# Transformer block: group norm, rotary attention and GELU MLP, two batches

A Trainium2 kernel in raw Bass, and a series of changes to it. Each change is traced through the code, then its result is given.

The kernel runs a transformer block for two batches of 512 tokens with 192 channels: a group norm, a LayerNorm, rotary attention with 12 heads, and a second LayerNorm with a GELU MLP. One list, `STEPS`, made of `HEAD`, the slots of `schedule()` and `TAIL`, is walked by every engine; ACT and DVE take some kinds of step a few slots later through `order()`. PE computes the attention scores twice, in `max` steps for the row maxima and, starting eleven slots later, in `exp` steps, which add the negated maximum before ACT exponentiates into the ring `probs` and `pv` multiplies by the values. `banks()` assigns the eight PSUM banks, and each bank's `filled` count and each kind's `read` count order PE against the engines that empty the bank. SP moves query and key groups through a DRAM scratch tensor into `q_st` and `k_st`, counted by `scr_ok` and `st_ok`.

## The inputs

The reference program's inputs, by name, type and shape:

~~~text
x: float32 [2, 16, 32, 192]
L0_conv_wq: float32 [192, 192]
L0_conv_bq: float32 [192]
L0_conv_wk: float32 [192, 192]
L0_conv_bk: float32 [192]
L0_conv_wv: float32 [192, 192]
L0_conv_bv: float32 [192]
L0_conv_wo: float32 [192, 192]
L0_conv_bo: float32 [192]
L0_conv_attn_biases: float32 [12, 2]
L0_conv_ln1_g: float32 [192]
L0_conv_ln1_b: float32 [192]
L0_conv_ln3_g: float32 [192]
L0_conv_ln3_b: float32 [192]
L0_conv_w1: float32 [192, 768]
L0_conv_b1: float32 [768]
L0_conv_w2: float32 [768, 192]
L0_conv_b2: float32 [192]
~~~

## The kernel

This version passes the check below. Parts that the changes do not touch are left out, as marked.

~~~python
import concourse.bass as bass
from concourse import mybir
from contextlib import ExitStack
fp32 = mybir.dt.float32
fp32r = mybir.dt.float32r
int32 = mybir.dt.int32
ALU = mybir.AluOpType
ACT = mybir.ActivationFunctionType
AX = mybir.AxisListType
P = 128
B, C, S, D = 2, 16, 32, 192
T = C * S
NT = T // P
NH, HD = 12, 16
F = 768
NF = F // P
GROUPS, GW = 32, D // 32
GJ = 4
NG = NH // GJ
EPS = 1e-5
KA, KB = P, D - P
DQK = 2 * D
ROW_BIAS, ROWS = 64, 100
HALF = 64
DATA = 3 * HD
NP = NH // 2
VW = 32
COL = {}
_at = 0
for _name, _n in (("ident", P), ("cos", NT * 4), ("sin", NT * 4), ("nsin", NT * 4), ("g1", 2), ("c1", 2), ("g3", 2),
                  ("c3", 2), ("b1", NF), ("bv", 2), ("qscale", 1), ("low", 1), ("ca", 1), ("cb", 1),
                  ("ab0", NH), ("ab1", NH)):
    COL[_name] = (_at, _at + _n)
    _at += _n
NSMALL = _at
NW = 3 * D + D + F
NWS = 3 * D + F
NROW = 2 * D + D + D
NPROB = 12
PER = 2 * NT
STEPS_B = NH * NT // 2
EXP_LAG = 11
WORK_BANKS, EXP_BANKS, MAX_BANKS = (0, 1), (2, 3, 4), (5, 6, 7)
HEAD = (
    ("sum", 0, 0), ("gn", 0, 0), ("centre", 0, 0), ("sum", 0, 1), ("wsplit", 0, 0),
    ("var", 0, 0), ("swap", 0, 0), ("scale", 0, 0), ("stats1", 0, 0), ("gn", 0, 1),
    ("stats1", 0, 1), ("swap", 0, 1), ("stats1", 0, 2), ("stats1", 0, 3), ("wbias", 0, 0),
    ("z1", 0, 0), ("z1", 0, 1), ("z1", 0, 2), ("sum", 1, 0), ("warm", 0, 0),
# ... lines 49 to 54 left out
FILL = (
# ... lines 56 to 73 left out
TAIL = (
    ("up", 0, 0), ("tr_o", 1, 2), ("up", 0, 1), ("up", 0, 2), ("tr_attn", 1, 0),
    ("tr_attn", 1, 1), ("up", 0, 3), ("out", 1, 0), ("out", 1, 1), ("up", 0, 4),
    ("stats3", 1, 0), ("stats3", 1, 1), ("stats3", 1, 2), ("stats3", 1, 3), ("z3", 1, 0),
    ("z3", 1, 1), ("up", 0, 5), ("z3", 1, 2), ("z3", 1, 3), ("down", 0, 0),
    ("norm3", 1, 0), ("down", 0, 1), ("norm3", 1, 1), ("up", 1, 0), ("low3", 1, 0),
    ("up", 1, 1), ("up", 1, 2), ("up", 1, 3), ("low3", 1, 1), ("up", 1, 4),
    ("up", 1, 5), ("down", 1, 0), ("down", 1, 1),
)
MAXROW_AT, PV_AT, TR_O_AT = 1, 2, (5, 5, 5, 5, 5)
def schedule():
    slots = {}
    def put(k, *steps):
        slots.setdefault(k, []).extend(steps)
    for k in range(B * STEPS_B):
        put(k, ("max", *divmod(k, STEPS_B)))
    for k in range(B * STEPS_B):
        b, u = divmod(k, STEPS_B)
        put(EXP_LAG + k, ("exp", b, u))
    for k in range(B * STEPS_B):
        b, u = divmod(k, STEPS_B)
        if u % PER == PER - 1:
            put(k, ("split", b, u // PER))
            put(k + MAXROW_AT, ("maxrow", b, u // PER))
        if u % 2:
            put(EXP_LAG + k + PV_AT, ("pv", b, u // 2))
        if u % PER == PER - 1 and k < B * STEPS_B - 1:
            put(EXP_LAG + k + TR_O_AT[k // PER], ("tr_o", b, u // PER))
    for k, step in FILL:
        put(k, step)
    return [(k, step) for k in sorted(slots) for step in slots[k]]
SLOTS = schedule()
MAX_WITH = {divmod(k - EXP_LAG, STEPS_B): divmod(k, STEPS_B) for k in range(EXP_LAG, B * STEPS_B)}
SPLIT = set(MAX_WITH.values())
MIDDLE = [step for _, step in SLOTS]
STEPS = [*HEAD, *MIDDLE, *TAIL]
GROUP_LIST = [(b, g) for b in range(B) for g in range(NG)]
FILLING = ("direct", "wbias", "gn", "norm1", "norm3", "proj", "tr_qk", "stack", "maxrow", "pv", "tr_o", "tr_attn", "out",
           "up", "down")
def banks():
    bank, turn, before, last, given = {}, {}, {}, {}, {}
    free, n = tuple(range(8)), 0
    after_max = STEPS.index(("max", B - 1, STEPS_B - 1))
    for at, step in enumerate(STEPS):
        kind, b, i = step
        if step == MIDDLE[0]:
            free = WORK_BANKS + EXP_BANKS
            given |= {k: last.get(k) for k in MAX_BANKS}
        elif step == ("exp", 0, 0):
            free = WORK_BANKS
            given |= {k: last.get(k) for k in EXP_BANKS}
        elif at == after_max + 1:
            free = free + MAX_BANKS
        elif step == TAIL[0]:
            free = tuple(range(8))
        if kind not in FILLING:
            continue
        if kind == "pv" and i % NT:
            for table in (bank, turn):
                table[step] = table[(kind, b, i - 1)]
            continue
        if kind == "pv":
            group = NG * b + i // NT
            k = WORK_BANKS[group % 2]
            free = WORK_BANKS[(group + 1) % 2:][:1] + tuple(f for f in free if f not in WORK_BANKS)
        else:
            k = free[n % len(free)]
            n += 1
        bank[step] = k
        before[step] = last.get(k)
        turn[step] = turn[last[k]] + 1 if k in last else 1
        last[k] = step
    return bank, turn, before, given, set(STEPS[after_max:])
BANK, TURN, BEFORE, GIVEN, AFTER_MAX = banks()
LATER = {"act": {"proj": 1, "norm1": 1, "tr_qk": 1, "maxrow": 0, "pv": 0, "tr_attn": 1, "norm3": 1, "stack": 1},
         "dve": {"tr_qk": 1, "low1": 1, "low3": 2, "tr_o": 1, "out": 1}}
SLOT_OF = {step: k for k, step in SLOTS}
NEXT = {before: step for step, before in BEFORE.items()}
def order(engine):
    def at(slot_step):
        slot, step = slot_step
        product = (step[0].replace("low", "norm"), *step[1:])
        limit = SLOT_OF.get(NEXT.get(product), slot + 5)
        later = LATER[engine].get(step[0], 0) + (step[0] == "proj" and step[2] >= NT)
        return max(slot, min(slot + later, limit))
    return [*HEAD, *(step for _, step in sorted(SLOTS, key=at)), *TAIL]
NTH = {}
# ... lines 161 to 167 left out
def build(nc, x, small, wa, wb, w2, rows, keyrows, table, out):
    ctx = ExitStack()
    with ctx:
        def sb(name, shape, dt=fp32):
            return ctx.enter_context(nc.sbuf_tensor(name, shape, dt))
        def sem(name):
            return ctx.enter_context(nc.semaphore(name))
        def view(ap, *dims):
            return bass.AP(tensor=ap.tensor, offset=ap.offset, ap=[list(ap.ap[0]), *[list(d) for d in dims]])
# ... lines 177 to 210 left out
        o_sb = base_sb
        b1_sb = sb("b1_sb", [P, NF])
        bv_sb = sb("bv_sb", [P, 2])
        bias_p = sb("bias_p", [2 * 32, DQK], fp32r)
        share = sb("share", [2 * 32, P], fp32r)
        sq = sb("sq", [P, GROUPS])
        rec = sb("rec", [P, NT, GJ])
        spare = qk_sb[:, :, :, :].rearrange("p t h d -> p (t h d)").rearrange("p (a t c) -> p a t c", a=2, t=NT)
        attn, flat = spare[:, 0], spare[:, 1]
        hid_sb = sb("hid_sb", [P, NF, T])
        cos_t, sin_t, turned, turned2 = (hid_sb[:, k] for k in range(4))
        swapped = [n3[2][:, P * j:P * (j + 1)] for j in range(4)]
        bias_s = sb("bias_s", [2 * 32, P], fp32r)
        scaled = view(hid_sb[:, NF // 2], [F, 2], [1, F])
        sel = n3[0:2]
        stat_g = sb("stat_g", [P, 2, GROUPS])
        stat = sb("stat", [P, NT, 6])
        mv = sb("mv", [P, NT, 2])
        newton = sb("newton", [P, 2, GROUPS])
        rstd = sb("rstd", [P, NT])
        shift = sb("shift", [P, 2, NT])
        pool_v = sb("pool_v", [P, GROUPS])
        half = sb("half", [P, GROUPS])
# ... lines 234 to 236 left out
        ps = [ctx.enter_context(nc.psum_tensor(f"bank{i}", [P, T], fp32))[:, :] for i in range(8)]
        scr = nc.dram_tensor("qk_scratch", (B, NG, 2 * GJ, 4 * HD, T), fp32, kind="Internal").ap()
# ... lines 239 to 312 left out
        def wait_read(eng, step):
            kind, b, n = step
            if kind == "gn":
                eng.wait_ge((centred, vars_ok)[n], (2, 1)[n] * (b + 1))
            elif kind == "stack":
                eng.wait_ge((stacked_q, stacked_k)[n % 2], n // 2 + 1)
            else:
                eng.wait_ge(read[kind], NTH[step])
        def wait_filled(eng, step):
            eng.wait_ge(filled[BANK[step]], TURN[step])
        def col(name, rows_=slice(None)):
            return small_sb[rows_, COL[name][0]:COL[name][1]]
        def work(step):
            return ps[BANK[step]]
        WRITES = 64
        def halves(i):
            return slice(HALF * i, HALF * (i + 1))
        FIRST = (P, 0)
        ROPES = ([(0, 0), (0, 1), (0, 2), (1, 3)], [(0, 3), (1, 0), (1, 1), (1, 2)])
        def rope(eng, e, b, n):
# ... lines 333 to 347 left out
            eng.tensor_tensor(partner[:, :, 1, :], low, view(col("sin")[:, at], [0, heads], [1, 4]), ALU.mult)\
               .then_inc(rot_ok[e], 1)
            eng.wait_ge(rot_ok[e], 3 * (times + 1))
            eng.tensor_tensor(both, own, partner, ALU.add).then_inc(rope_ok[n], 1)
        def wait_stacks(eng, b, p):
            g = p // 2
            if b == 0 and g == 0:
                eng.wait_ge(stacked_q, p + 1)
                eng.wait_ge(stacked_k, p + 1)
                return
            eng.wait_ge(st_ok[g], 64 * (b + (g > 0)))
            eng.wait_ge(st_const[b], 32)
            if b:
                eng.wait_ge(bias_rows[b], 32)
        def wait_pv(eng, i):
            g, t = divmod(i // GJ, NT)
            if t == NT - 1:
                wait_filled(eng, ("pv", g // NG, NT * (g % NG) + t))
            else:
                eng.wait_ge(pv_used, (NT - 1) * g + t + 1)
        PIECES = ((0, 3 * D, 0, col("g1")), (4 * D, 4 * D + F, 3 * D, col("g3")))
        def scale(eng, b):
            eng.wait_ge(squared, 2 * (b + 1))
            if b:
                eng.wait_ge(rstd_ok, 2)
            yv = view(y_sb[:, b], [D, NT], [GW, GROUPS], [1, GW])
            eng.tensor_tensor(yv, yv, view(stat_g[:, 1, :], [0, NT], [1, GROUPS], [0, GW]), ALU.mult)\
               .then_inc(gn_ok, 1)
        @block.sync
        def _(sp):
            tokens = "b (v c) s d -> b (c s) v d"
            xv, ov = x.rearrange(tokens, v=NT), out.rearrange(tokens, v=NT)
            for half_ in range(2):
                tiles = slice(2 * half_, 2 * half_ + 2)
                sp.dma_start(x_sb[:, 0, tiles], xv[0][:, tiles]).then_inc(x_in[half_], 16)
            sp.dma_start(wa_sb[:], wa).then_inc(wa_in, 16)
            for half_ in range(2):
                sp.dma_start(wb_sb[KB * half_:KB * (half_ + 1), :], wb).then_inc(wb_in, 16)
            sp.dma_start(rows_sb[:], rows.partition_broadcast(P)).then_inc(rows_in, 16)
            sp.dma_start(view(cos_t, [1, 2 * T]), table).then_inc(table_in, 16)
            sp.dma_start(x_sb[:, 1], xv[1]).then_inc(x_in[2], 16)
            sp.wait_ge(zero_ok, 1)
            for i in range(2):
                sp.dma_start(base_sb[HALF * i + DATA:HALF * (i + 1), :], keyrows[0:C, :]).then_inc(key_in, 16)
            sp.dma_start(w2_sb[:], w2).then_inc(w2_in, 16)
            def constant_rows(b, first):
                for i in range(2):
                    rows_ = slice(HALF * i + DATA, HALF * (i + 1))
                    sp.dma_start(q_st[rows_, b, first:, :].bitcast(fp32), view(base_sb[rows_, :], [0, NP - first], [1, T]))\
                        .then_inc(st_const[b], 16)
            sp.wait_ge(key_in, 32)
            constant_rows(0, 2)
            def load_group(b, g):
                sp.wait_ge(scr_ok[g], WRITES * (b + (g > 0)))
                if b == 0:
                    sp.wait_ge(bias_rows[0], NP - 2)
                for st, at, first in ((q_st, 0, 0), (k_st, GJ, 1)):
                    for i in range(2):
                        src = scr[b, g, at + i:at + GJ:2, HD * first:HD * (first + 3), :].rearrange("h r t -> r h t")
                        sp.dma_start(st[HALF * i:HALF * i + DATA, b, 2 * g:2 * g + 2, :].bitcast(fp32), src)\
                            .then_inc(st_ok[g], 16)
            for step in STEPS:
                kind, b, n = step
                if kind == "tr_qk" and (b or n):
                    if b and n == 0:
                        wait_filled(sp, ("stack", 0, GJ - 1))
                        constant_rows(1, 0)
                        sp.wait_ge(bias_rows[0], NP - 2)
                        for i in range(2):
                            rows_ = slice(HALF * i + DATA, HALF * (i + 1))
                            sp.dma_start(k_st[rows_, 1].bitcast(fp32), k_st[rows_, 0].bitcast(fp32)).then_inc(bias_rows[1], 16)
                    blocks = scr[b, n].rearrange("h (k r) t -> h k r t", k=4)
                    sp.wait_ge(h_ok, NG * b + n + 1)
                    for k in (1, 2):
                        sp.dma_start(blocks[:, k], qk_h[:, n, :].bitcast(fp32)).then_inc(scr_ok[n], 16)
                    sp.wait_ge(l_ok, NG * b + n + 1)
                    for k in range(2):
                        sp.dma_start(blocks[GJ * k:GJ * (k + 1), 3 * k], qk_l[halves(k), n, :].bitcast(fp32)).then_inc(scr_ok[n], 16)
                    load_group(b, n)
                if kind == "down":
                    sp.wait_ge(out_ok, 2 * b + n + 1)
                    sp.dma_start(ov[b][:, 2 * n:2 * n + 2], y_out[:, 2 * n:2 * n + 2, :]).then_inc(stored, 16)
            sp.wait_ge(stored, 16 * 2 * B)
        @block.gpsimd
        def _(pool):
# ... lines 433 to 436 left out
            pool.memset(half[:], -0.5).then_inc(eps_ok, 1)
            pool.memset(negmax_p[:].bitcast(fp32), 0.0).then_inc(neg_ok, 1)
            def weights_low(which):
                lo, hi, at, gain = PIECES[which]
                chunks = ((wa_sb, wa_h, wa_l), (wb_sb, wb_h, wb_l))
                for c, (w, high, dst) in enumerate(chunks):
                    pool.wait_ge(*((wa_in, 16), (wb_in, 32))[c])
                    if which:
                        pool.wait_ge(wl_ok[0], c + 1)
                        pool.wait_ge(direct_ok, 3)
                    pool.tensor_scalar(scaled[:, c, 0:hi - lo], w[:, lo:hi], gain[:, c:c + 1], None, ALU.mult)\
                        .then_inc(w_scaled, 1)
                for c, (w, high, dst) in enumerate(chunks):
                    pool.wait_ge(w_scaled, 2 * which + c + 1)
                    pool.wait_ge(wh_ok[which], c + 1)
                    pool.tensor_tensor(dst[:, at:at + hi - lo], scaled[:, c, 0:hi - lo],
                                       high[:, at:at + hi - lo].bitcast(fp32), ALU.subtract).then_inc(wl_ok[which], 1)
            def selections():
                for part in range(2):
                    pool.memset(sel[part][:].bitcast(fp32), 0.0).then_inc(sel_ok, 1)
                pool.wait_ge(sel_ok, 2)
                for n in range(GJ):
                    jj, is_k = divmod(n, 2)
                    for part, at, times in ((0, HD * (1 - is_k), 2), (1, 2 * HD * is_k, 1)):
                        dst = view(sel[part][:, P * n + at:], [HALF, 2], [HD, times], [1, HD])
                        src = view(col("ident")[:, HALF * is_k + 2 * HD * jj:], [HD, 2], [0, times], [1, HD])
                        pool.tensor_copy(dst, src).then_inc(sel_ok, 1)
            def constants():
                pool.tensor_copy(ident_r[:], col("ident")).then_inc(ident_ok, 1)
                pool.wait_ge(key_in, 32)
                pool.tensor_copy(base_r, base_sb[:]).then_inc(base_ok, 1)
                pool.wait_ge(pairs_ok, 1)
                for jj in range(2):
                    pool.tensor_scalar(k_one[:, jj, :], col("ident"), 0.0, pair_rows[:, jj:jj + 1], ALU.mult, ALU.add)\
                        .then_inc(one_ok, 1)
            def bias_rows_of_keys():
                pool.wait_ge(coef_ok, 1)
                for p in range(2, NP):
                    pool.tensor_scalar(k_st[:, 0, p, :], base_sb[:], coef[:, 1, p:p + 1], coef[:, 3, p:p + 1],
                                       ALU.mult, ALU.add).then_inc(bias_rows[0], 1)
            rstds = 0
            def rsqrt(dst, var, n):
                v = pool_v[:, 0:n]
                pool.tensor_scalar(v, var, EPS, None, ALU.add).then_inc(pool_v_ok, 1)
                pool.wait_ge(pool_v_ok, rstds + 1)
                pool.tensor_tensor(dst, v, half[:, 0:n], ALU.pow).then_inc(rstd_ok, 1)
                pool.wait_ge(rstd_ok, rstds + 1)
            pool.wait_ge(small_in, 16)
            pool.wait_ge(eps_ok, 1)
            for step in STEPS:
                kind, b, n = step
                if step == ("var", 1, 0):
                    pool.wait_ge(vars_ok, b + 1)
                    rsqrt(stat_g[:, 1, :], stat_g[:, 0, :], GROUPS)
                    rstds += 1
                if step == ("scale", 1, 0):
                    scale(pool, b)
                if step == ("wsplit", 0, 1):
                    weights_low(1)
                if step == ("wsplit", 0, 0):
                    weights_low(0)
# ... lines 498 to 504 left out
                if kind in ("stats1", "stats3") and n == NT - 1:
                    pool.wait_ge(stats_ok, b + 1 + (B if kind == "stats3" else 0))
                    rsqrt(rstd[:], mv[:, :, 1], NT)
                    rstds += 1
# ... lines 509 to 512 left out
                if kind == "residual":
# ... lines 514 to 516 left out
                    b2r = view(rows_sb[:, NROW - D:NROW], [0, NT], [1, D])
                    pool.tensor_tensor(x_sb[:, b], x_sb[:, b], b2r, ALU.add).then_inc(xb2_ok, 1)
                    pool.wait_ge(z_ok, NT * (b + 1))
                    pool.wait_ge(wbias_ok, 4)
# ... lines 521 to 527 left out
        def _(act):
            act.dma_start(small_sb[:], small).then_inc(small_in, 16)
            def weights_high(which, c):
                lo, hi, at, gain = PIECES[which]
                w, dst = ((wa_sb, wa_h), (wb_sb, wb_h))[c]
                act.activation(dst[:, at:at + hi - lo], w[:, lo:hi], ACT.Copy, scale=gain[:, c:c + 1])\
                   .then_inc(wh_ok[which], 1)
# ... lines 535 to 538 left out
            for step in order("act"):
# ... lines 540 to 610 left out
                if kind == "maxrow":
                    wait_filled(act, step)
                    if NTH[step] > 2:
                        act.wait_ge(exp_filled, GJ * NT * (NTH[step] - 2))
                    act.activation(q_max[:, (NTH[step] - 1) % 2, :], work(step), ACT.Copy).then_inc(mrow_ok, 1)
                if kind == "exp":
                    for _ in range(2):
                        if exps >= NPROB:
                            wait_pv(act, exps - NPROB)
                        act.wait_ge(exp_filled, exps + 1)
                        act.activation(probs[:, exps % NPROB, :], ps[EXP_BANKS[exps % len(EXP_BANKS)]], ACT.Exp)\
                           .then_inc(exp_ok, 1)
                        exps += 1
                if kind == "pv" and n % NT == NT - 1:
                    wait_filled(act, step)
                    if NTH[step] > 1:
                        wait_filled(act, ("tr_o", *GROUP_LIST[NTH[step] - 2]))
                    act.wait_ge(st_const[0], 32)
                    act.wait_ge(st_const[1], 32)
                    act.wait_ge(base_ok, 1)
                    act.wait_ge(bias_rows[0], NP - 2)
                    act.activation(o_sb[:], work(step), ACT.Copy).then_inc(o_ok, 1)
                if kind == "tr_attn":
                    wait_filled(act, step)
                    if b:
                        wait_filled(act, ("out", 0, 1))
                    m, dst = ((KA, at_a), (KB, at_b))[n]
                    act.wait_ge(wl_ok[0], 2)
                    act.wait_ge(wbias_ok, 4)
                    act.activation(dst, work(step)[0:m, :], ACT.Copy).then_inc(at_ok, 1)
                if kind == "up":
                    wait_filled(act, step)
                    act.wait_ge(wbias_ok, 4)
                    if b:
                        wait_filled(act, ("down", 0, 1))
                    else:
                        act.wait_ge(h_ok, 1)
                    act.activation(hid_sb[:, n, :], work(step), ACT.Gelu, bias=b1_sb[:, n:n + 1]).then_inc(hid_ok, 1)
        @block.tensor
        def _(pe):
            ident = col("ident")
            def turn(step, src, m, ok=None, count=0):
                for t in range(NT):
                    if ok is rope_ok:
                        pe.wait_ge(rope_ok[t], count + 1)
                    elif ok is not None:
                        pe.wait_ge(ok, count + t + 1)
                    mm = pe.transpose(work(step)[0:m, P * t:P * (t + 1)], src(t), ident)
                return mm
            def contract(dst, left, right, more=False):
                pairs = ((0, 0), (0, 1), (1, 0), (2, 2), (2, 3))
                for k, (i, j) in enumerate(pairs):
                    mm = pe.matmul(dst, left(i), right(j), start=(k == 0), stop=(k == len(pairs) - 1 and not more))
                return mm
            def weights(lo, hi):
                return lambda j: (wa_h, wa_l, wb_h, wb_l)[j][:, lo:hi]
            def tile(t):
                return slice(P * t, P * (t + 1))
            pe.wait_ge(const_ok, 1)
            maxs = exps = 0
            taken_back = []
            def wait_max_bank(i=0):
                bank = MAX_BANKS[(maxs + i) % len(MAX_BANKS)]
                if maxs + i >= len(MAX_BANKS):
                    pe.wait_ge(max_ok, maxs + i + 1 - len(MAX_BANKS))
                elif GIVEN[bank]:
                    wait_read(pe, GIVEN[bank])
            def wait_exp_bank(i):
                bank = EXP_BANKS[(exps + i) % len(EXP_BANKS)]
                if exps + i >= len(EXP_BANKS):
                    pe.wait_ge(exp_ok, exps + i + 1 - len(EXP_BANKS))
                elif GIVEN[bank]:
                    wait_read(pe, GIVEN[bank])
            def exp_bank(i):
                return ps[EXP_BANKS[(exps + i) % len(EXP_BANKS)]]
            def score_max(b, n, i):
                nonlocal maxs
                p, t = divmod(n, NT)
                wait_max_bank()
                pe.matmul(ps[MAX_BANKS[maxs % len(MAX_BANKS)]], q_st[halves(i), b, p, tile(t)],
                          k_st[halves(i), b, p, :], start=True, stop=True).then_inc(max_filled, 1)
                maxs += 1
            for at, step in enumerate(STEPS):
                kind, b, n = step
                if kind in FILLING:
                    if BEFORE.get(step):
                        wait_read(pe, BEFORE[step])
                    if step in AFTER_MAX and BANK[step] in EXP_BANKS + MAX_BANKS and not BANK[step] in taken_back:
                        taken_back.append(BANK[step])
                        pe.wait_ge(exp_ok if BANK[step] in EXP_BANKS else max_ok, NT * NH * B)
                    w = work(step)
                if kind == "warm":
# ... lines 703 to 711 left out
                if kind == "wbias":
# ... lines 713 to 715 left out
                    if n in (0, 3):
                        if n == 3:
                            pe.wait_ge(wbias_ok, NTH[("wbias", 0, 1)])
                        shifts = (col("c1"), bv_sb)[n == 3]
                        lo, hi = ((0, DQK), (3 * D, 4 * D))[n == 3]
# ... lines 721 to 751 left out
                if kind == "proj":
                    if n == 0:
                        pe.wait_ge(n1l_ok, 2 * b + 2)
                        pe.wait_ge(wl_ok[0], 2)
                        pe.wait_ge(bias_ok, 1)
                        pe.wait_ge(const_ok, 2)
# ... lines 758 to 773 left out
                    mm = pe.matmul(w, ident_r[:], base_r, start=False, stop=True)
                if kind == "tr_qk":
                    mm = turn(step, lambda t: view(qk_sb[:, t, 2 * GJ * n, :], [1, P]), P, rope_ok, b)
                if kind == "maxrow":
                    pe.wait_ge(split_ok, NTH[step])
                    pe.wait_ge(ident_ok, 1)
                    for t in range(NT):
                        mm = pe.matmul(w[:, tile(t)], negmax_p[:, t].rearrange("p a j -> p (a j)"), ident_r[:],
                                       start=True, stop=True)
                if kind == "max" and n % NT == 0:
                    wait_stacks(pe, b, n // NT)
                if kind == "max":
                    score_max(b, n, 0)
                    if (b, n) not in SPLIT:
                        score_max(b, n, 1)
                if kind == "exp":
                    g, t, jj = n // PER, n % PER // 2, n % 2
                    p = 2 * g + jj
                    if n % PER == 0:
                        pe.wait_ge(mrow_ok, NG * b + g + 1)
                        pe.wait_ge(one_ok, 2)
                    for i in (1, 0):
                        wait_exp_bank(1 - i)
                        pe.matmul(exp_bank(1 - i), k_st[halves(i), b, p, tile(t)], q_st[halves(i), b, p, :], start=True, stop=False)
                        pe.matmul(exp_bank(1 - i), k_one[halves(i), jj, :], q_max[halves(i), (NG * b + g) % 2, :],
                                  start=False, stop=True).then_inc(exp_filled, 1)
                    exps += 2
                    if (b, n) in MAX_WITH:
                        score_max(*MAX_WITH[b, n], 1)
                if kind == "pv":
                    g, t = divmod(n, NT)
                    first = NH * NT * b + GJ * n
                    if n == 0:
                        pe.wait_ge(proj_ok, (NT + 2) * (b + 1))
                    pe.wait_ge(exp_ok, first + GJ)
                    for j in range(GJ):
                        mm = pe.matmul(w[VW * j:VW * (j + 1), :], v_sb[:, b, t, GJ * g + j, :],
                                       probs[:, (first + (j ^ 1)) % NPROB, :], start=(t == 0), stop=(t == NT - 1),
                                       tile_position=(0, VW * j))
                if kind == "tr_o":
                    pe.wait_ge(o_ok, NTH[step])
                    mm = turn(step, lambda t: o_sb[:, tile(t)], P)
                if kind == "tr_attn":
                    if n == 0:
                        pe.wait_ge(attn_ok, NG * (b + 1))
                    lo, hi = ((0, KA), (KA, D))[n]
                    mm = turn(step, lambda t: attn[:, t, lo:hi], hi - lo)
# ... lines 821 to 828 left out
                if kind == "up":
                    if n == 0:
                        pe.wait_ge(n3l_ok, 2 * (b + 1))
                        pe.wait_ge(wl_ok[1], 2)
                    lo = 3 * D + P * n
                    pairs = ((0, 0), (1, 0), (0, 1), (2, 2), (3, 2))
                    for k, (i, j) in enumerate(pairs):
                        mm = pe.matmul(w, weights(lo, lo + P)(i), n3[j][:], start=(k == 0), stop=(k == len(pairs) - 1))
                if kind == "down":
                    pe.wait_ge(w2_in, 16)
                    for k in range(2):
                        for f in range(NF):
                            if n == 0 and k == 0:
                                pe.wait_ge(hid_ok, NF * b + f + 1)
                            mm = pe.matmul(w[:, D * k:D * (k + 1)], hid_sb[:, f, tile(2 * n + k)], w2_sb[:, f, :],
                                           start=(f == 0), stop=(f == NF - 1))
                if kind == "pv" and n % NT < NT - 1:
                    mm.then_inc(pv_used, 1)
                elif kind in FILLING:
                    mm.then_inc(filled[BANK[step]], 1)
        @block.vector
        def _(dve):
            links = [0]
            def link(ins):
                links[0] += 1
                ins.then_inc(dve_chain, 1)
                dve.wait_ge(dve_chain, links[0])
            def sum_groups(src, ready):
                for k in range(2):
                    dve.wait_ge(*ready[k])
                    dve.tensor_reduce(sums[:, k], view(src[:, 2 * k], [GW, GROUPS], [D, 2], [1, GW]), AX.XY, ALU.add)\
                       .then_inc(summed, 1)
            def stats(src, t):
                dve.bn_stats(stat[:, t, :], src[:, t, :]).then_inc(dve_chain, 1)
                links[0] += 1
                if t == NT - 1:
                    dve.wait_ge(dve_chain, links[0])
                    for k in range(NT):
                        dve.bn_aggr(mv[:, k, :], stat[:, k, :])\
                           .then_inc(*((stats_ok, 1) if k == NT - 1 else (dve_chain, 1)))
                    links[0] += NT - 1
            def normed(src, t, count):
                dve.wait_ge(rstd_ok, count)
                dve.tensor_scalar(z_sb[:, t, :], src[:, t, :], mv[:, t, 0:1], rstd[:, t:t + 1],
                                  ALU.subtract, ALU.mult).then_inc(z_ok, 1)
            def coefficients():
                dve.wait_ge(small_in, 16)
                dve.tensor_reduce(pair_rows[:], view(col("ident"), [2, 2], [HALF, 2], [1, 2]), AX.XY, ALU.add).then_inc(pairs_ok, 1)
                dve.wait_ge(key_in, 32)
                link(dve.tensor_reduce(is_bias[:, 0:1], base_sb[:], AX.X, ALU.max))
                dve.tensor_scalar(is_bias[:, 1:2], is_bias[:, 0:1], -1.0, 1.0, ALU.mult, ALU.add).then_inc(dve_chain, 1)
                links[0] += 1
                for i in range(2):
                    dve.tensor_tensor(coef[halves(i), 2, :], col("ab0", halves(i))[:, i::2], col("ab1", halves(i))[:, i::2],
                                      ALU.subtract).then_inc(dve_chain, 1)
                    links[0] += 1
                dve.wait_ge(dve_chain, links[0])
                link(dve.tensor_scalar(coef[:, 1, :], coef[:, 2, :], is_bias[:, 0:1], is_bias[:, 1:2], ALU.mult, ALU.add))
                link(dve.tensor_scalar(coef[:, 0, :], coef[:, 2, :], is_bias[:, 0:1], None, ALU.mult))
                link(dve.tensor_copy(coef[:, 2, :].bitcast(fp32r), coef[:, 0, :]))
                dve.tensor_tensor(coef[:, 3, :], coef[:, 2, :], coef[:, 0, :], ALU.subtract).then_inc(coef_ok, 1)
            maxs = 0
            for step in order("dve"):
# ... lines 892 to 906 left out
                if kind == "var":
                    var_step = ("gn", b, 1)
                    wait_filled(dve, var_step)
                    if b:
                        dve.tensor_copy(stat_g[:, 0, :], work(var_step)[:, 0:GROUPS]).then_inc(vars_ok, 1)
                    else:
                        v, t, r = newton[:, 0, :], newton[:, 1, :], stat_g[:, 1, :]
                        dve.tensor_scalar(v, work(var_step)[:, 0:GROUPS], EPS, None, ALU.add).then_inc(vars_ok, 1)
                        dve.wait_ge(std_ok, 2)
                        link(dve.reciprocal(r, sq[:]))
# ... lines 917 to 926 left out
                    wait_filled(dve, step)
                if kind == "wbias" and n == 0:
                    dve.wait_ge(rows_in, 16)
                    half_rows = rows_sb[0:64, 0:DQK]
                    dve.tensor_tensor(half_rows, half_rows, work(step)[0:64, 0:DQK], ALU.add).then_inc(wbias_ok, 1)
                    dve.wait_ge(wbias_ok, 1)
                    link(dve.tensor_copy(bias_p[:], half_rows))
                    dve.tensor_tensor(bias_p[32:64, :], rows_sb[32:64, 0:DQK], bias_p[32:64, :].bitcast(fp32),
                                      ALU.subtract).then_inc(bias_ok, 1)
                    coefficients()
                if kind == "wbias" and n == 1:
                    link(dve.tensor_tensor(bv_sb[:, 0:1], col("bv")[:, 0:1], work(step)[:, 0:1], ALU.add))
                    dve.tensor_tensor(bv_sb[0:KB, 1:2], col("bv", slice(0, KB))[:, 1:2], work(step)[0:KB, 1:2], ALU.add)\
                       .then_inc(wbias_ok, 1)
                if kind == "wbias" and n == 2:
                    dve.tensor_tensor(b1_sb[:], col("b1"), work(step)[:, 0:NF], ALU.add).then_inc(wbias_ok, 1)
                if kind == "wbias" and n == 3:
                    dve.tensor_tensor(rows_sb[:, DQK:3 * D], rows_sb[:, DQK:3 * D], work(step)[:, 0:D], ALU.add)\
                       .then_inc(wbias_ok, 1)
                if kind in ("low1", "low3"):
                    full = work((kind.replace("low", "norm"), b, n))
                    dve.wait_ge(n1h_ok if kind == "low1" else n3h_ok, 2 * b + n + 1)
                    dst = n1 if kind == "low1" else n3
                    if n == 0:
                        ins = dve.tensor_tensor(dst[1][:], full, dst[0][:].bitcast(fp32), ALU.subtract)
                    else:
                        ins = dve.tensor_tensor(dst[2][KB:P, :], full[0:KB, :], dst[2][0:KB, :].bitcast(fp32),
                                                ALU.subtract)
                    ins.then_inc(n1l_ok if kind == "low1" else n3l_ok, 1)
                if kind == "z1" and b == 0:
                    normed(y_sb[:, b], n, 1)
# ... lines 958 to 960 left out
                if kind == "z3":
                    wait_filled(dve, ("norm1", 1, 1) if b == 0 else ("norm3", 0, 1))
                    normed(flat, n, 4 + b)
                if kind == "direct":
# ... lines 965 to 967 left out
                    dve.tensor_tensor((turned, turned2)[n], work(step), (cos_t, sin_t)[n], ALU.mult)\
                       .then_inc(direct_ok, 1)
                    if n == 1:
                        dve.wait_ge(direct_ok, 2)
                        dve.tensor_tensor(turned, turned, turned2, ALU.add).then_inc(direct_ok, 1)
                if kind == "parts":
# ... lines 974 to 1034 left out
def kernel(**inputs):
# ... lines 1036 to 1040 left out
    def chunks(v):
        a = np.zeros((P, 2), f)
        a[:, 0] = v[:KA]
        a[:, 1] = np.tile(v[KA:], 2)
        return a
# ... lines 1046 to 1058 left out
    def turns(q, k):
        both = np.stack([a.reshape(-1, NG, GJ * HD) for a in (q, k)], axis=2)
        return both.reshape(*q.shape[:-1], 2 * D)
# ... lines 1062 to 1078 left out
    args = [nc.dram_tensor(k, v.shape, fp32, kind="ExternalInput").ap() for k, v in arrays.items()]
    out = nc.dram_tensor("out_0", (B, C, S, D), fp32, kind="ExternalOutput").ap()
# ... lines 1081 to 1083 left out
~~~

## The check

Each version is built for the chip and then run in the instruction-level simulator with its race detector on. The run must end, and the outputs must be finite and agree with the reference within bounds. A version can fail by a data race (a PSUM bank conflict among them), a semaphore race, a deadlock, NaN or inf, wrong values, a read of memory that it has not written, or a refusal by the build. The simulator fills memory that was never written with NaN and refuses most reads of bytes that still belong to an earlier tile.

## Change 1, to the kernel above

~~~diff
--- before.py
+++ after.py
@@ -36,7 +36,7 @@
 NW = 3 * D + D + F
 NWS = 3 * D + F
 NROW = 2 * D + D + D
-NPROB = 12
+NPROB = 8
 PER = 2 * NT
 STEPS_B = NH * NT // 2
 EXP_LAG = 11
@@ -80,7 +80,7 @@
     ("up", 1, 1), ("up", 1, 2), ("up", 1, 3), ("low3", 1, 1), ("up", 1, 4),
     ("up", 1, 5), ("down", 1, 0), ("down", 1, 1),
 )
-MAXROW_AT, PV_AT, TR_O_AT = 1, 2, (5, 5, 5, 5, 5)
+MAXROW_AT, PV_AT, TR_O_AT = 1, 1, (5, 5, 5, 5, 5)
 def schedule():
     slots = {}
     def put(k, *steps):
@@ -217,11 +217,11 @@
         rec = sb("rec", [P, NT, GJ])
         spare = qk_sb[:, :, :, :].rearrange("p t h d -> p (t h d)").rearrange("p (a t c) -> p a t c", a=2, t=NT)
         attn, flat = spare[:, 0], spare[:, 1]
-        hid_sb = sb("hid_sb", [P, NF, T])
-        cos_t, sin_t, turned, turned2 = (hid_sb[:, k] for k in range(4))
+        hid_sb = sb("hid_sb", [P, B, NF, T])
+        cos_t, sin_t, turned, turned2 = (hid_sb[:, 0, k] for k in range(4))
         swapped = [n3[2][:, P * j:P * (j + 1)] for j in range(4)]
         bias_s = sb("bias_s", [2 * 32, P], fp32r)
-        scaled = view(hid_sb[:, NF // 2], [F, 2], [1, F])
+        scaled = view(hid_sb[:, B - 1, 0], [F, 2], [1, F])
         sel = n3[0:2]
         stat_g = sb("stat_g", [P, 2, GROUPS])
         stat = sb("stat", [P, NT, 6])
@@ -443,7 +443,6 @@
                     pool.wait_ge(*((wa_in, 16), (wb_in, 32))[c])
                     if which:
                         pool.wait_ge(wl_ok[0], c + 1)
-                        pool.wait_ge(direct_ok, 3)
                     pool.tensor_scalar(scaled[:, c, 0:hi - lo], w[:, lo:hi], gain[:, c:c + 1], None, ALU.mult)\
                         .then_inc(w_scaled, 1)
                 for c, (w, high, dst) in enumerate(chunks):
@@ -641,11 +640,7 @@
                 if kind == "up":
                     wait_filled(act, step)
                     act.wait_ge(wbias_ok, 4)
-                    if b:
-                        wait_filled(act, ("down", 0, 1))
-                    else:
-                        act.wait_ge(h_ok, 1)
-                    act.activation(hid_sb[:, n, :], work(step), ACT.Gelu, bias=b1_sb[:, n:n + 1]).then_inc(hid_ok, 1)
+                    act.activation(hid_sb[:, b, n, :], work(step), ACT.Gelu, bias=b1_sb[:, n:n + 1]).then_inc(hid_ok, 1)
         @block.tensor
         def _(pe):
             ident = col("ident")
@@ -795,6 +790,7 @@
                     for i in (1, 0):
                         wait_exp_bank(1 - i)
                         pe.matmul(exp_bank(1 - i), k_st[halves(i), b, p, tile(t)], q_st[halves(i), b, p, :], start=True, stop=False)
+                    for i in (1, 0):
                         pe.matmul(exp_bank(1 - i), k_one[halves(i), jj, :], q_max[halves(i), (NG * b + g) % 2, :],
                                   start=False, stop=True).then_inc(exp_filled, 1)
                     exps += 2
@@ -840,7 +836,7 @@
                         for f in range(NF):
                             if n == 0 and k == 0:
                                 pe.wait_ge(hid_ok, NF * b + f + 1)
-                            mm = pe.matmul(w[:, D * k:D * (k + 1)], hid_sb[:, f, tile(2 * n + k)], w2_sb[:, f, :],
+                            mm = pe.matmul(w[:, D * k:D * (k + 1)], hid_sb[:, b, f, tile(2 * n + k)], w2_sb[:, f, :],
                                            start=(f == 0), stop=(f == NF - 1))
                 if kind == "pv" and n % NT < NT - 1:
                     mm.then_inc(pv_used, 1)
~~~

The change shortens `probs` to eight slots, runs `pv` one slot sooner, gives `hid_sb` a part per batch, drops three waits and regroups the `exp` matmuls. Two things are to be checked: whether `exp` and `pv` can share the eight slots without overwriting or mutual waiting, and whether all uses of `cos_t`, `sin_t`, `turned`, `turned2` and `scaled` end before GELU writes those bytes.

ACT writes exponential e into `probs[:, exps % NPROB, :]` and from e = 8 first calls `wait_pv(act, exps - NPROB)`, which awaits pv (e - 8) // 4. The increment sits on that pv's fourth matmul, and MATMULs complete in program order, so the slot's readers are done. pv m, at slot 2m + 13, awaits `exp_ok` of 4m + 4; those exponentials need pv m - 2 at most. Exp step 2m + 2 stands before pv m and its two bank waits reach 4m + 3, again pv m - 2. Nothing overwrites and no circle forms.

`scaled` covers 2 * 768 columns, three tiles of batch 1's part; `cos_t` to `turned2` keep four tiles of batch 0's part. The overlap guarded by `pool.wait_ge(direct_ok, 3)` is gone. Every `up` step stands in `TAIL`, behind `max` (0, 8), where PE awaited `st_ok[1]` of 64; SP issued those loads after `h_ok` of 2, so `filled` implies the dropped `h_ok` of 1. ("up", 1, 0) awaits `wl_ok[1]` of 2, Pool's last read of `scaled`. `down` reads its own batch's part, so batch 1's GELU overwrites nothing it needs.

Verdict: it passes the check.

Result: the version passed the check.

## Change 2, to the kernel above

~~~diff
--- before.py
+++ after.py
@@ -373,6 +373,13 @@
             yv = view(y_sb[:, b], [D, NT], [GW, GROUPS], [1, GW])
             eng.tensor_tensor(yv, yv, view(stat_g[:, 1, :], [0, NT], [1, GROUPS], [0, GW]), ALU.mult)\
                .then_inc(gn_ok, 1)
+        def weights_low(eng, which, c):
+            lo, hi, at, gain = PIECES[which]
+            high, dst = ((wa_h, wa_l), (wb_h, wb_l))[c]
+            eng.wait_ge(w_scaled, 2 * which + c + 1)
+            eng.wait_ge(wh_ok[which], c + 1)
+            eng.tensor_tensor(dst[:, at:at + hi - lo], scaled[:, c, 0:hi - lo],
+                              high[:, at:at + hi - lo].bitcast(fp32), ALU.subtract).then_inc(wl_ok[which], 1)
         @block.sync
         def _(sp):
             tokens = "b (v c) s d -> b (c s) v d"
@@ -413,6 +420,7 @@
                         wait_filled(sp, ("stack", 0, GJ - 1))
                         constant_rows(1, 0)
                         sp.wait_ge(bias_rows[0], NP - 2)
+                        sp.wait_ge(stacked_k, 2)
                         for i in range(2):
                             rows_ = slice(HALF * i + DATA, HALF * (i + 1))
                             sp.dma_start(k_st[rows_, 1].bitcast(fp32), k_st[rows_, 0].bitcast(fp32)).then_inc(bias_rows[1], 16)
~~~

The change adds a three-argument `weights_low` beside the shared helpers and makes SP wait for `stacked_k` to reach 2 before it copies the bias rows of `k_st` to batch 1. Two things are to be checked: whether Pool's calls `weights_low(0)` and `weights_low(1)` reach a function with their signature, and whether `stacked_k` reaches 2 without needing anything SP issues after that wait.

Pool's block function contains its own `def weights_low(which):`. A def inside a function binds a name local to that function, and the calls `weights_low(0)` and `weights_low(1)` stand in the same function, so they resolve to the one-argument version. The new three-argument def binds the name one scope further out, in `build`, and the diff adds no call of it. Pool issues the same instructions, and `w_scaled` and `wl_ok` keep their counts.

By `wait_read`, `stack` step n counts on `stacked_q` for even n and on `stacked_k` for odd n, up to n // 2 + 1; so `stacked_k` reaches 2 when ("stack", 0, 3) is read. SP has just passed `wait_filled(sp, ("stack", 0, GJ - 1))`, so PE has already finished that product. After the new wait SP issues the copies that raise `bias_rows[1]` and batch 1's stores and loads. PE awaits `bias_rows[1]` and batch 1's `st_ok` in `wait_stacks` from `max` (1, 0), slot 24. It awaits `stacked_k` of 2 at `max` (0, 4), slot 4, twenty slots sooner. The count therefore does not hang on SP's later work.

Verdict: it passes the check.

Result: the version passed the check.

## Change 3, on top of change 1

~~~diff
--- before.py
+++ after.py
@@ -86,15 +86,12 @@
     def put(k, *steps):
         slots.setdefault(k, []).extend(steps)
     for k in range(B * STEPS_B):
-        put(k, ("max", *divmod(k, STEPS_B)))
-    for k in range(B * STEPS_B):
         b, u = divmod(k, STEPS_B)
-        put(EXP_LAG + k, ("exp", b, u))
-    for k in range(B * STEPS_B):
-        b, u = divmod(k, STEPS_B)
+        put(k, ("max", b, u))
         if u % PER == PER - 1:
             put(k, ("split", b, u // PER))
             put(k + MAXROW_AT, ("maxrow", b, u // PER))
+        put(EXP_LAG + k, ("exp", b, u))
         if u % 2:
             put(EXP_LAG + k + PV_AT, ("pv", b, u // 2))
         if u % PER == PER - 1 and k < B * STEPS_B - 1:
@@ -103,8 +100,6 @@
         put(k, step)
     return [(k, step) for k in sorted(slots) for step in slots[k]]
 SLOTS = schedule()
-MAX_WITH = {divmod(k - EXP_LAG, STEPS_B): divmod(k, STEPS_B) for k in range(EXP_LAG, B * STEPS_B)}
-SPLIT = set(MAX_WITH.values())
 MIDDLE = [step for _, step in SLOTS]
 STEPS = [*HEAD, *MIDDLE, *TAIL]
 GROUP_LIST = [(b, g) for b in range(B) for g in range(NG)]
@@ -676,15 +671,6 @@
                     pe.wait_ge(exp_ok, exps + i + 1 - len(EXP_BANKS))
                 elif GIVEN[bank]:
                     wait_read(pe, GIVEN[bank])
-            def exp_bank(i):
-                return ps[EXP_BANKS[(exps + i) % len(EXP_BANKS)]]
-            def score_max(b, n, i):
-                nonlocal maxs
-                p, t = divmod(n, NT)
-                wait_max_bank()
-                pe.matmul(ps[MAX_BANKS[maxs % len(MAX_BANKS)]], q_st[halves(i), b, p, tile(t)],
-                          k_st[halves(i), b, p, :], start=True, stop=True).then_inc(max_filled, 1)
-                maxs += 1
             for at, step in enumerate(STEPS):
                 kind, b, n = step
                 if kind in FILLING:
@@ -775,27 +761,31 @@
                     for t in range(NT):
                         mm = pe.matmul(w[:, tile(t)], negmax_p[:, t].rearrange("p a j -> p (a j)"), ident_r[:],
                                        start=True, stop=True)
-                if kind == "max" and n % NT == 0:
-                    wait_stacks(pe, b, n // NT)
                 if kind == "max":
-                    score_max(b, n, 0)
-                    if (b, n) not in SPLIT:
-                        score_max(b, n, 1)
+                    p, t = divmod(n, NT)
+                    if t == 0:
+                        wait_stacks(pe, b, p)
+                    for i in range(2):
+                        wait_max_bank(i)
+                    for i in range(2):
+                        pe.matmul(ps[MAX_BANKS[(maxs + i) % len(MAX_BANKS)]], q_st[halves(i), b, p, tile(t)],
+                                  k_st[halves(i), b, p, :], start=True, stop=True).then_inc(max_filled, 1)
+                    maxs += 2
                 if kind == "exp":
                     g, t, jj = n // PER, n % PER // 2, n % 2
                     p = 2 * g + jj
                     if n % PER == 0:
                         pe.wait_ge(mrow_ok, NG * b + g + 1)
                         pe.wait_ge(one_ok, 2)
-                    for i in (1, 0):
-                        wait_exp_bank(1 - i)
-                        pe.matmul(exp_bank(1 - i), k_st[halves(i), b, p, tile(t)], q_st[halves(i), b, p, :], start=True, stop=False)
-                    for i in (1, 0):
-                        pe.matmul(exp_bank(1 - i), k_one[halves(i), jj, :], q_max[halves(i), (NG * b + g) % 2, :],
+                    for i in range(2):
+                        wait_exp_bank(i)
+                    pair = [ps[EXP_BANKS[(exps + i) % len(EXP_BANKS)]] for i in range(2)]
+                    for i in range(2):
+                        pe.matmul(pair[i], k_st[halves(i), b, p, tile(t)], q_st[halves(i), b, p, :], start=True, stop=False)
+                    for i in range(2):
+                        pe.matmul(pair[i], k_one[halves(i), jj, :], q_max[halves(i), (NG * b + g) % 2, :],
                                   start=False, stop=True).then_inc(exp_filled, 1)
                     exps += 2
-                    if (b, n) in MAX_WITH:
-                        score_max(*MAX_WITH[b, n], 1)
                 if kind == "pv":
                     g, t = divmod(n, NT)
                     first = NH * NT * b + GJ * n
@@ -804,7 +794,7 @@
                     pe.wait_ge(exp_ok, first + GJ)
                     for j in range(GJ):
                         mm = pe.matmul(w[VW * j:VW * (j + 1), :], v_sb[:, b, t, GJ * g + j, :],
-                                       probs[:, (first + (j ^ 1)) % NPROB, :], start=(t == 0), stop=(t == NT - 1),
+                                       probs[:, (first + j) % NPROB, :], start=(t == 0), stop=(t == NT - 1),
                                        tile_position=(0, VW * j))
                 if kind == "tr_o":
                     pe.wait_ge(o_ok, NTH[step])
~~~

The change builds the schedule in one loop, issues both halves of each `max` together, removes `MAX_WITH` and `SPLIT`, and fills the `exp` banks in ascending order of half. Two things are to be checked: whether `probs[:, (first + j) % NPROB, :]` belongs to the same head as its `v_sb` operand, and whether the remaining code, DVE's `max` included, agrees with the new fill order and names.

Exp step u = 8g + 2t + jj now fills `pair[0]` from half 0 and `pair[1]` from half 1, so exponential 2u + i belongs to half i of pair 2g + jj. `load_group` puts scratch heads `at + i` and `at + i + 2` into half i of pairs 2g and 2g + 1, so that half is head 2jj + i of the group. For pv n = 4g + t, `first` is 48b + 16g + 4t, and head j = 2jj + i lies at `first + j`. `v_sb[:, b, t, GJ * g + j, :]` is the same head.

In the version it starts from, slot k from 11 on issued `max` half 0, then `exp`, then half 1, with no other `max` fill between, and earlier slots issued both halves in the `max` step; fills 2k and 2k + 1 were halves 0 and 1. They still are, so a reader going by `max_filled` meets the same halves in the same banks. Both bank waits now come first; the second asks `max_ok` of `maxs` - 1, which earlier fills cover. The merged loop puts `maxrow`, `pv` and `exp` before `max` within a slot, but the `split` that `maxrow` awaits and the exponentials that `pv` awaits lie in earlier slots, `exp` no longer issues score maxima, and `wait_stacks` precedes both halves. The printed uses of `score_max`, `exp_bank`, `MAX_WITH` and `SPLIT` go with the definitions.

Verdict: it passes the check.

Result: the version passed the check.

## Change 4, to the kernel above

~~~diff
--- before.py
+++ after.py
@@ -485,7 +485,7 @@
             pool.wait_ge(eps_ok, 1)
             for step in STEPS:
                 kind, b, n = step
-                if step == ("var", 1, 0):
+                if step == ("scale", 1, 0):
                     pool.wait_ge(vars_ok, b + 1)
                     rsqrt(stat_g[:, 1, :], stat_g[:, 0, :], GROUPS)
                     rstds += 1
~~~

The change moves Pool's `rsqrt` of the second batch's group variance from step ("var", 1, 0) to step ("scale", 1, 0), just before `scale`. Two things are to be checked: whether `rstd_ok` still counts the `rsqrt` calls in the order that its waits assume, and whether `stat_g[:, 0, :]` holds batch 1's variance, with `stat_g[:, 1, :]` free to be overwritten, at the later place.

Pool calls `rsqrt` at ("stats1", 0, 3), which `HEAD` places before ("sum", 1, 0) and so before batch 1's group norm; that call makes `rstd_ok` 1, the count awaited by `z1` of batch 0. The moved call enters with `rstds` at 1 or more and ends with `pool.wait_ge(rstd_ok, rstds + 1)`, so `scale`, directly behind it, finds its 2. `z3` of batch 0 waits for ("norm1", 1, 1), which is made from the `y_sb[:, 1]` that `scale` multiplies, and for a count of 4: batch 1's calls for the group variance and for `stats1` lie within it.

DVE copies batch 1's variance into `stat_g[:, 0, :]` and raises `vars_ok` to 2. Batch 0's `var` raised it to 1 without writing that half, and with B = 2 no third `var` follows. `pool.wait_ge(vars_ok, b + 1)` moves along with the call, with b = 1 at either step. Pool writes `stat_g[:, 1, :]` behind that same wait and no earlier in its own order than before, so every earlier ordering against batch 0's reads remains. Pool issues nothing in between, and the result of the call is read by `scale`, behind it, so no circle can close.

Verdict: it passes the check.

Result: the version passed the check.

## Change 5, on top of change 1

~~~diff
--- before.py
+++ after.py
@@ -86,15 +86,12 @@
     def put(k, *steps):
         slots.setdefault(k, []).extend(steps)
     for k in range(B * STEPS_B):
-        put(k, ("max", *divmod(k, STEPS_B)))
-    for k in range(B * STEPS_B):
         b, u = divmod(k, STEPS_B)
-        put(EXP_LAG + k, ("exp", b, u))
-    for k in range(B * STEPS_B):
-        b, u = divmod(k, STEPS_B)
+        put(k, ("max", b, u))
         if u % PER == PER - 1:
             put(k, ("split", b, u // PER))
             put(k + MAXROW_AT, ("maxrow", b, u // PER))
+        put(EXP_LAG + k, ("exp", b, u))
         if u % 2:
             put(EXP_LAG + k + PV_AT, ("pv", b, u // 2))
         if u % PER == PER - 1 and k < B * STEPS_B - 1:
~~~

The change merges the three loops of `schedule()` over `k` into one, which alters the order of steps within a slot and keeps `MAX_WITH` and `SPLIT`. Two things are to be checked: whether the two halves of each `max` enter `MAX_BANKS` in the order in which DVE reads them, and whether `wait_stacks` precedes every `score_max` that reads a new pair of `q_st` and `k_st`.

In the merged loop, slot s receives `exp` in trip k = s - 11 and `max` in trip k = s, so PE meets `exp` first. The `exp` step ends with `score_max(*MAX_WITH[b, n], 1)`. In slot 11 this puts half 1 of `max` (0, 11) into fill 22, and the `max` step then puts half 0 into fill 23. In the version it starts from, all `max` steps were put first and even fills were half 0. The halves are exchanged, a fault of values at most, to be looked for in the outputs after the run.

`wait_stacks` is called at `n % NT == 0` of the `max` step. For n = 11 to 15, pairs 2 and 3, `max` (0, 8) has already awaited `st_ok[1]`. Slot 16 opens pair 4, group 2. There `exp` (0, 5) issues `score_max(0, 16, 1)` as fill 32, into bank 7, behind `max_ok` of 30 alone. It reads `k_st[halves(1), 0, 4, :]`, which SP's `load_group(0, 2)` writes under `st_ok[2]`. The wait for 64 follows, in ("max", 0, 16). Nothing orders this matmul's read behind the DMA's write: a data race on `k_st`, met during the run.

Verdict: it fails with a data race.

Result: the version failed with a data race.

~~~text
RaceCondition: Single-core race (core 0)
READ(k_st) without proper synchronization with prior op WRITE(k_st) that updates st_ok2 to 64, but this READ only waited on st_ok2 >= 0. The prior op is SDMA packets on HWDGE queue of SP (qSPDynamicHW) engines 0,1,2,3,4,5,6,7,8,9,10,11,12,13,14,15 (#28 on engine 0).
Prior Instruction I-90 :  SP DMACopy out=[dt.float32@k_st_set+395264:[[6144, 48], [512, 2], [1, 512]]] in=[dt.float32@qk_scratch_set+696320:[[512, 48], [65536, 2], [1, 512]]] queue=qSPDynamicHW mode=Copy oob_is_err=True cce_op=AluOpType.bypass single_packet=False ant_dge_precooked=True  update:S[st_ok2]+=16
[cut]
~~~
